# Causal linear attention followed by a top-2 mixture of eight experts

A Trainium2 kernel in raw Bass, and a series of changes to it. Each change is traced through the code, then its result is given.

The kernel takes 2048 tokens in four slices of four 128-token chunks. For each slice PE projects and forms 16 head-group outputs, ACT and DVE move and scale PSUM results, and DVE keeps the running `state`. Pool normalises and adds biases, and the attention output is added into the residual through PSUM bank 7. The second norm and the gate choose two experts per token; Pool scatters the rows of `yr` into `ybuf`, from which SP loads 128-row blocks for the expert matmuls, and Pool scatters the weighted results into `zbuf`. Every engine has its own instruction stream, and only counted semaphores order the streams.

## The inputs

The reference program's inputs, by name, type and shape:

~~~text
L0_attn_x: float32 [1, 2048, 128]
L0_attn_Wq: float32 [128, 1024]
L0_attn_bq: float32 [1024]
L0_attn_Wk: float32 [128, 1024]
L0_attn_bk: float32 [1024]
L0_attn_Wv: float32 [128, 1024]
L0_attn_bv: float32 [1024]
L0_attn_Wo: float32 [1024, 128]
L0_attn_bo: float32 [128]
L0_ffn_gate_w: float32 [128, 8]
L0_ffn_w1: float32 [8, 128, 512]
L0_ffn_b1: float32 [8, 512]
L0_ffn_w2: float32 [8, 512, 128]
L0_ffn_b2: float32 [8, 128]
~~~

## The kernel

This version passes the check below. Parts that the changes do not touch are left out, as marked.

~~~python
import math
from contextlib import ExitStack
import numpy as np
import concourse.bass as bass
from concourse import mybir
ALU = mybir.AluOpType
ACT = mybir.ActivationFunctionType
AX = mybir.AxisListType
F32 = mybir.dt.float32
F32R = mybir.dt.float32r
U32 = mybir.dt.uint32
I32 = mybir.dt.int32
P = 128
T, D = 2048, 128
H, DH = 16, 64
HD = H * DH
E, F = 8, 512
EPS = 1e-5
DEN_MIN = 1e-6
NC = T // P
SC = 4
NS = NC // SC
ST = SC * P
NP = H // 2
VW = DH + 1
CS = 2 * VW
GH = 4
NG = H // GH
FB = F // P
QK_JOBS = 2 * NP
V_JOBS = 2 * SC
K_JOBS = 2 * SC
GROUPS = SC * NG
PH = 2 * GH
PAIRS = GROUPS // 2
V_AT = {2 * _m + 2: _m for _m in range(V_JOBS - 1)}
K_ORDER = ((0, 0), (1, 0), (2, 0), (0, 1), (1, 1), (2, 1), (3, 0), (3, 1))
K_AT = {6: 0, 8: 1, 10: 2, 11: 3, 12: 4, 14: 5, 15: 6}
COMB_AT, BIAS_AT, BIAS_AFTER = 7, 9, 4
OT_AT, WO_AT, YT_AT, GATE_AT = 3, 5, 11, 14
STATS_AFTER, NORM_AFTER, NORMED_AFTER, YLOW_AFTER, BEST_AFTER = 1, 2, 3, 5, 6
TB = P
UNITS = tuple((i, range(SC)) for i in range(NS - 1)) + ((NS - 1, range(2)), (NS - 1, range(2, SC)))
NU = len(UNITS)
def full_after(tokens):
    return -(-(2 * tokens - E * (TB - 1)) // TB)
TABLES = (2, 4)
FIRST = (0, full_after(T - SC * P))
NB = (2 * T + E * (TB - 1)) // TB
COUNT = (FIRST[1], NB - FIRST[1])
PITCH = 2 * T
PLACES = E * PITCH - T
ROW = D + 16
QC = E * T // TB
BR = T // P
ROWS_AT = ((0, 2), (1, 3), (2, 5), (3, 6), (4, 7), (5, 9), (6, 10), (7, 11))
RESULTS_AT = {3: (0, 1), 4: (2,), 8: (3, 4), 9: (5,), 10: (6, 7), 11: (8,), 12: (9, 10), 13: (11,), 14: (12, 13)}
LATE_ROWS_AT = {1: ((NU - 2, 2),), 2: ((NU - 2, 3),), 5: ((NU - 1, 0), (NU - 1, 1)), 6: ((NU - 1, 2),), 7: ((NU - 1, 3),)}
PACED = 14
ONE_Q, FULL_Q, START_Q, E_Q, AT_Q = 48, 56, 57, 58, 59
YR, ZR, WR, XR = 10, 8, 6, 4
def moe_block(nc, x, Wq, bq, Wk, bk, Wv, bv, Wo, bo, gate_w, w1, b1, w2, b2,
              c_rot, c_pair, c_ident, c_small, c_tri, c_ids, out, ybuf, zbuf):
    with ExitStack() as ctx:
        def sb(name, shape, dt=F32):
            return ctx.enter_context(nc.sbuf_tensor(name, shape, dt))
        def sem(name):
            return ctx.enter_context(nc.semaphore(name))
        ps = ctx.enter_context(nc.psum_tensor("ps", [P, 8, 512], F32))
# ... lines 70 to 141 left out
        def sb_attn(name, shape, dt=F32):
            return attn.enter_context(nc.sbuf_tensor(name, shape, dt))
        W = sb_attn("W", [P, 6, HD], F32R)
# ... lines 145 to 265 left out
        def _(sp):
            xv = x.rearrange("a (c p) d -> p (a c) d", p=P)
            sp.dma_start(x_sb[:, 0:SC, :], xv[:, 0:SC, :]).then_inc(x_in[0], 16)
            sp.dma_start(w_in[1], Wk).then_inc(wl_in[1], 16)
            sp.dma_start(ident[:], c_ident).then_inc(brow_in, 16)
            sp.dma_start(w_in[2], Wv).then_inc(wl_in[2], 16)
            sp.dma_start(rot[:], c_rot.rearrange("p (a c) -> p a c", a=4)).then_inc(row_in, 16)
            sp.dma_start(bv_all[:], bv.rearrange("(a n) -> a n", a=1).broadcast_to([P, HD])).then_inc(row_in, 16)
            sp.dma_start(gate_sb[:], gate_w).then_inc(row_in, 16)
            sp.dma_start(w_in[0], Wq).then_inc(wl_in[0], 16)
            for c in range(SC):
                sp.dma_start(pair[:, c, :], c_pair[:, c, :]).then_inc(pair_in[c], 16)
            sp.dma_start(bo_all[:], bo.rearrange("(a n) -> a n", a=1).broadcast_to([P, D])).then_inc(c_in, 16)
            for k in range(1, NS):
                sp.dma_start(x_sb[:, k * SC:(k + 1) * SC, :], xv[:, k * SC:(k + 1) * SC, :]).then_inc(x_in[k], 16)
            sp.wait_ge(memsets, 2)
            sp.dma_start(b2_sb[0:E, :], b2).then_inc(c_in, 16)
            sp.dma_start(small[:], c_small).then_inc(c_in, 16)
            sp.dma_start(wo_sb[:], Wo.rearrange("(b p) n -> p b n", p=P)).then_inc(c_in, 16)
            sp.dma_start(on[:, 1, 0:4, :], c_tri.rearrange("p s (h d) -> p (s h) d", d=DH)).then_inc(tri_in, 16)
            sp.dma_start(ids[:], c_ids).then_inc(tri_in, 16)
            def pair_in_next(i, c):
                sp.wait_ge(am_ok, i * PAIRS + (c + 1) * 2)
                sp.dma_start(pair[:, c, :], c_pair[:, (i + 1) * SC + c, :]).then_inc(pair_in[c], 16)
            def blank_next(e):
                sp.dma_start(ybuf[e * PITCH:e * PITCH + T, :].rearrange("(p s) w -> p (s w)", p=P),
                             blank[:].rearrange("p s w -> p (s w)")).then_inc(blank_out, 16)
            sp.wait_ge(memsets, 6)
            for e in range(2):
# ... lines 295 to 299 left out
            for e in range(6, E):
                sp.wait_ge(big_ps, QK_JOBS + 2 + 6 * (e - 6))
                blank_next(e)
            sp.dma_start(ybuf[PLACES:PLACES + TB, :], blank[:, 0, :]).then_inc(blank_out, 16)
            for e in range(E):
                sp.dma_start(b1q[e * QC // E:(e + 1) * QC // E, :], b1[e:e + 1, :].broadcast_to([QC // E, F])
# ... lines 306 to 314 left out
            def load_block(b):
                if b >= YR:
                    sp.wait_ge(z_out[(b - YR) % ZR], 16 * ((b - YR) // ZR + 1))
                at = sp.value_load(tab[0:1, 1, b:b + 1], min_val=0, max_val=PLACES)
                sp.dma_start(yb[b % YR][:], ybuf[bass.ds(at, TB), :]).then_inc(yb_in[b % YR], 16)
                if b >= WR:
                    sp.wait_ge(h_ps, 2 * (b - WR) + 2)
                sp.dma_start(w1b[b % WR][:], w1[bass.ds(at // PITCH, 1), :, :].rearrange("e p n -> p (e n)")
                             ).then_inc(w1_in[b % WR], 16)
            def unit_landed(u):
                sp.wait_ge(y_out[u], 16 * 2 * len(UNITS[u][1]))
            for u in range(TABLES[0] + 1):
                unit_landed(u)
# ... lines 328 to 338 left out
            for k in range(ZR):
                sp.wait_ge(z_out[k], 16 * len(range(k, NB, ZR)))
            for k in range(NS):
                sp.dma_start(zin[:, 0, k * SC:(k + 1) * SC, :], zv[:, 0, k * SC:(k + 1) * SC, :]).then_inc(zin_in[k], 16)
            for k in (1, 3):
                sp.wait_ge(out_ok, k + 1)
                sp.dma_start(ov[:, k * SC:(k + 1) * SC, :], acc[:, k * SC:(k + 1) * SC, :]).then_inc(stored, 16)
            sp.wait_ge(stored, 16 * NS)
        @block.gpsimd
        def _(pool):
            pool.memset(neg_half[:], -0.5).then_inc(memsets, 1)
            pool.memset(b2_sb[:], 0.0).then_inc(memsets, 1)
            pool.memset(combT[:], 0.0).then_inc(memsets, 1)
            pool.wait_ge(memsets, 1)
            def first_root(k):
                pool.wait_ge(var1, k + 1)
                pool.tensor_tensor(rstd[:, k * SC:(k + 1) * SC], veps[:, k * SC:(k + 1) * SC],
                                   neg_half[:, 0:SC], ALU.pow).then_inc(rstd1_ok, 1)
            first_root(0)
            pool.memset(state[:], 0.0).then_inc(memsets, 1)
            pool.memset(blank[:], 0.0).then_inc(memsets, 1)
            pool.wait_ge(memsets, 5)
            pool.memset(blank[:, :, D:D + 1].bitcast(U32), 0xFFFF).then_inc(memsets, 1)
            for k in range(1, NS):
                first_root(k)
            def normalise(i, c):
                pool.wait_ge(rden_ok, i * SC + c + 1)
                if c >= 2:
                    pool.wait_ge(oT_ps, i * 2 * SC + 2 * (c - 1))
                pool.tensor_tensor(on[:, c % 2, :, :], tcs[:, c % 2, :, 0:DH],
                                   rden[:, c % 2, :, None].broadcast_to([P, H, DH]), ALU.mult
                                   ).then_inc(on_ok, 1)
            def open_residual(i):
                pool.wait_ge(xh_ok, (i + 1) * SC)
                tile = x_sb[:, i * SC:(i + 1) * SC, :]
                pool.tensor_tensor(tile, tile, bo_all[:, None, :].broadcast_to([P, SC, D]), ALU.add).then_inc(x2_open, 1)
            def normed(i):
                for c in range(SC):
                    k = i * SC + c
                    pool.tensor_scalar(xh[:, c, :], x_sb[:, k, :], mv[:, k, 0:1], rstd[:, k:k + 1],
                                       ALU.subtract, ALU.mult).then_inc(xh_ok, 1)
            def root(u):
                n = len(UNITS[u][1])
                pool.wait_ge(var2, u + 1)
                pool.tensor_tensor(rstd2[:, 0:n], veps2[:, 0:n], neg_half[:, 0:n], ALU.pow).then_inc(rstd2_ok, 1)
            def second_rows(u):
                i, cs = UNITS[u]
                here = slice(cs[0], cs[-1] + 1)
                if 1 <= u <= NS - 1:
                    pool.wait_ge(y_out[u - 1], 16 * 2 * SC)
                pool.tensor_copy(yr[:, :, here, D].bitcast(U32), ids[:, :, i * SC + cs[0]:i * SC + cs[-1] + 1])
                pool.wait_ge(yh_ok, u + 1)
                pool.tensor_copy(yr[:, 1, here, 0:D], yr[:, 0, here, 0:D]).then_inc(rows_ok, 1)
            def rows_out(u, m):
                cs = UNITS[u][1]
                if m == 0:
                    pool.wait_ge(rows_ok, u + 1)
                    pool.wait_ge(slot_ok, u + 1)
                    pool.wait_ge(wts_ok, u + 1)
                    if u == 0:
                        pool.wait_ge(blank_out, 16 * (E + 1))
                k, c = m // len(cs), cs[m % len(cs)]
                pool.indirect_dma_start(ybuf, bass.IndirectOffsetOnAxis(ap=slot[:, k, c:c + 1], axis=0),
                                        yr[:, k, c, :], None).then_inc(y_out[u], 16)
            def rows_paced(i, c):
                for m, groups in ROWS_AT:
                    if groups // NG == c:
                        pool.wait_ge(st_ok, i * GROUPS + groups)
                        rows_out(i - 1, m)
            def attention(i):
                if i >= 1:
                    root(i - 1)
                    second_rows(i - 1)
                for c in range(SC):
                    if i >= 1 and c < 2:
                        pool.wait_ge(oT_ps, (i - 1) * 2 * SC + 2 * (c + SC - 1))
                    if i == 0 and c == 1:
                        pool.wait_ge(tri_ok, 1)
                    if c == 0:
                        if i == 0:
                            pool.wait_ge(c_in, 16 * 4)
                        open_residual(i)
                    if i >= 1:
                        rows_paced(i, c)
                    normalise(i, c)
                    if c == 0 and i + 1 < NS:
                        if i == 0:
                            pool.wait_ge(mv1_ok, NS)
                            pool.wait_ge(rstd1_ok, NS)
                        pool.wait_ge(xT_ps, i + 1)
                        normed(i + 1)
                    if i == NS - 1 and c == 2:
                        root(NS - 1)
            def results_out(b):
                if b >= PACED:
                    pool.wait_ge(z_ok, b + 1)
                pool.indirect_dma_start(zbuf, bass.IndirectOffsetOnAxis(ap=yb[b % YR][:, D:D + 1].bitcast(U32), axis=0),
                                        z[:, b % ZR, :], None, bounds_check=2 * T - 1, oob_is_err=False).then_inc(z_out[b % ZR], 16)
            for i in range(NS):
                attention(i)
            second_rows(NS - 1)
            root(NS)
            rows_out(NS - 1, 0)
            rows_out(NS - 1, 1)
            for k in range(1, PACED + 1):
                pool.wait_ge(z_ok, k)
                for u, m in LATE_ROWS_AT.get(k, ()):
                    rows_out(u, m)
                for b in RESULTS_AT.get(k, ()):
                    results_out(b)
                if k == 2:
                    second_rows(NS)
            for b in range(PACED, NB):
                results_out(b)
        @block.scalar
        def _(act):
            act.dma_start(brows[0:NP, :], bq.rearrange("(r p) -> r p", p=P)).then_inc(brow_in, 16)
            act.dma_start(brows[NP:2 * NP, :], bk.rearrange("(r p) -> r p", p=P)).then_inc(brow_in, 16)
            act.wait_ge(memsets, 1)
            act.activation(warm[:], neg_half[:, 0:1], ACT.Gelu)
            for k in (1, 2, 0):
                act.wait_ge(wl_in[k], 16)
                act.activation(w_hi[k][:], w_in[k], ACT.Copy).then_inc(whi_ok, 1)
                if k == 1:
                    act.wait_ge(bT_ps, 1)
                    act.activation(bcols[:], ps[:, 7, 0:2 * NP], ACT.Copy).then_inc(bT_ok, 1)
                    act.wait_ge(xT_ps, 1)
                    act.activation(xT_hi[:], ps[:, 6, :], ACT.Copy).then_inc(xThi_ok, 1)
            act.wait_ge(row_in, 16 * 3)
            act.activation(gate_hi[:], gate_sb[:], ACT.Copy).then_inc(whi_ok, 1)
            act.wait_ge(bT_ok, 1)
            def turn_out(i, c):
                for half in range(2):
                    act.wait_ge(oT_ps, i * 2 * SC + 2 * c + half + 1)
                    act.activation(oT[:, c % 2, half * 4:half * 4 + 4, :],
                                   ps[:, 6 + half, :].rearrange("p (a b) -> p a b", b=P), ACT.Copy
                                   ).then_inc(oT_ok, 1)
            def front(i, tail):
                def keys(m):
                    act.wait_ge(kn_ps, i * K_JOBS + m + 1)
                    c, half = K_ORDER[m]
                    act.activation(kn[:, c, half * 512:half * 512 + 512], ps[:, 5, :], ACT.Copy).then_inc(kn_ok, 1)
                for j in range(QK_JOBS):
                    if j in K_AT:
                        keys(K_AT[j])
                    dst = (kT if j < NP else qT)[:, j % NP, :]
                    col = (NP if j < NP else 0) + j % NP
                    act.wait_ge(big_ps, i * QK_JOBS + j + 1)
                    act.activation(dst, ps[:, j % 4, :], ACT.Relu, bias=bcols[:, col:col + 1]).then_inc(big_ok, 1)
                    if tail and j == OT_AT:
                        turn_out(i - 1, SC - 1)
                    if tail and j == YT_AT:
                        y_turned(i - 1, 6)
                    if i >= 2 and j == COMB_AT:
                        comb_turned(i - 2)
                keys(K_JOBS - 1)
            def y_turned(u, bank):
                n = len(UNITS[u][1]) * P
                act.wait_ge(yT_ps, u + 1)
                act.activation(yT_hi[:, 0:n], ps[:, bank, 0:n], ACT.Copy).then_inc(yThi_ok, 1)
            def share(u):
                cs = UNITS[u][1]
                act.wait_ge(gap_ok, u + 1)
                act.activation(th[:, cs[0]:cs[-1] + 1], gap[:, cs[0]:cs[-1] + 1], ACT.Tanh, scale=0.5).then_inc(th_ok, 1)
            def x_turned(i):
                act.wait_ge(xT_ps, i + 1)
                act.activation(xT_hi[:], ps[:, 6, :], ACT.Copy).then_inc(xThi_ok, 1)
            def comb_turned(i):
                act.wait_ge(cT_ps, i + 1)
                if i >= 1:
                    act.wait_ge(b2_ps, i)
                act.wait_ge(memsets, 4)
                act.activation(combT[0:E, :, :], ps[0:E, 7, :].rearrange("p (a b) -> p a b", b=P), ACT.Copy).then_inc(cT_ok, 1)
            def out_sums(i, n):
                act.wait_ge(o_ps, i * GROUPS + n + 1)
                if n == 0:
                    act.wait_ge(v_rot, i * V_JOBS + V_JOBS)
                if n >= 2:
                    act.wait_ge(tcs_ok, i * GROUPS + n - 1)
                act.activation(os[:, n % 2, :, 0:CS], ps[:, 2 + 2 * (n % 2):4 + 2 * (n % 2), CS:2 * CS],
                               ACT.Copy).then_inc(os_ok, 1)
            def attention(i, tail):
                for n in range(GROUPS - 2):
                    c, g = n // NG, n % NG
                    if g == 2 and c >= 1:
                        turn_out(i, c - 1)
                    out_sums(i, n)
                    if tail and n == 1:
                        share(i - 1)
                    if i == 0 and n == 1:
                        act.wait_ge(tri_in, 16 * 2)
                        act.activation(tri[:].rearrange("p s (h d) -> p (s h) d", d=DH), on[:, 1, 0:4, :], ACT.Copy
                                       ).then_inc(tri_ok, 1)
                    if n == GROUPS - 5 and i + 1 < NS:
                        x_turned(i + 1)
                turn_out(i, SC - 2)
            def last_pair(i):
                out_sums(i, GROUPS - 2)
                out_sums(i, GROUPS - 1)
# ... lines 538 to 573 left out
            for k in range(ZR):
                act.wait_ge(z_out[k], 16 * len(range(k, NB, ZR)))
            for k in range(NS):
                act.dma_start(zin[:, 1, k * SC:(k + 1) * SC, :], zv[:, 1, k * SC:(k + 1) * SC, :]).then_inc(zin_in[k], 16)
# ... lines 578 to 581 left out
        def _(dve):
            def norm1_stats(k):
                dve.wait_ge(x_in[k], 16)
                for c in range(k * SC, (k + 1) * SC):
                    last = dve.bn_stats(st6[:, c, :], x_sb[:, c, :])
                last.then_inc(bn1_ok, 1)
                dve.wait_ge(bn1_ok, k + 1)
                for c in range(k * SC, (k + 1) * SC):
                    last = dve.bn_aggr(mv[:, c, :], st6[:, c, :])
                last.then_inc(mv1_ok, 1)
                dve.wait_ge(mv1_ok, k + 1)
                dve.tensor_scalar(veps[:, k * SC:(k + 1) * SC], mv[:, k * SC:(k + 1) * SC, 1], EPS, None, ALU.add
                                  ).then_inc(var1, 1)
            def normed(i):
                for c in range(SC):
                    dve.tensor_scalar(xh[:, c, :], x_sb[:, i * SC + c, :],
                                      mv[:, i * SC + c, 0:1], rstd[:, i * SC + c:i * SC + c + 1],
                                      ALU.subtract, ALU.mult).then_inc(xh_ok, 1)
            def low_half(k, count):
                dve.wait_ge(whi_ok, count)
                dve.tensor_tensor(w_lo[k][:], w_in[k], f32(w_hi[k][:]), ALU.subtract).then_inc(wlo_ok, 1)
            def angles(i):
                dve.tensor_copy(cs4[:], rot[:, :, i * SC:(i + 1) * SC]).then_inc(cs_ok, 1)
            def x_low(i):
                dve.wait_ge(xThi_ok, i + 1)
                dve.tensor_tensor(xT_lo[:], ps[:, 6, :], f32(xT_hi[:]), ALU.subtract).then_inc(xTlo_ok, 1)
            def ones_columns(i):
                dve.wait_ge(cs_ok, i + 1)
                for c in range(SC):
                    for s in range(2):
                        last = dve.tensor_copy(vcs[:, c, :, s, DH], cs4[:, s, c:c + 1].broadcast_to([P, H]))
                last.then_inc(vone, 1)
# ... lines 614 to 627 left out
            def front(i, tail):
                angles(i)
                ones_columns(i)
                for m in range(V_JOBS):
                    if m == V_JOBS - 1:
                        if not tail:
                            dve.wait_ge(c_in, 16 * 4)
                        masked(i, 0)
                    if not tail and 4 <= m < NS + 3:
                        norm1_stats(m - 3)
                    values(i, m, tail)
                    if not tail and m == 0:
                        low_half(0, 3)
                        dve.wait_ge(whi_ok, 4)
                        dve.tensor_tensor(gate_lo[:], gate_sb[:], f32(gate_hi[:]), ALU.subtract).then_inc(wlo_ok, 1)
                    if tail and m == STATS_AFTER:
                        norm2_stats(i - 1)
                    if tail and m == NORM_AFTER:
                        norm2(i - 1)
                    if tail and m == NORMED_AFTER:
                        normed2(i - 1)
                    if i >= 2 and m == BIAS_AFTER:
                        open_sum(i - 2)
                    if tail and m == YLOW_AFTER:
                        y_low(i - 1)
                    if tail and m == BEST_AFTER:
                        best_two(i - 1)
# ... lines 655 to 664 left out
            def taken(i, n, opening=False):
                c, g = n // NG, n % NG
                if g == 0 and c >= 2:
                    dve.wait_ge(on_ok, i * SC + c - 1)
                dve.wait_ge(os_ok, i * GROUPS + n + 1)
                ob = ps[:, 2 + 2 * (n % 2):4 + 2 * (n % 2), 0:CS]
                dve.tensor_tensor(state[:, 2 * g:2 * g + 2, :], ps[:, 2 + 2 * (n % 2):4 + 2 * (n % 2), 2 * CS:3 * CS],
                                  state[:, 2 * g:2 * g + 2, :], ALU.add).then_inc(st_ok, 1)
                taker = tcs[:, c % 2, g * GH:(g + 1) * GH, :].rearrange("p (r b) v -> p r (b v)", r=2)
                if opening:
                    dve.tensor_copy(taker, ob).then_inc(tcs_ok, 1)
                else:
                    dve.scalar_tensor_tensor(out=taker, in0=os[:, n % 2, :, 0:CS], scalar=cs4[:, 2, c:c + 1],
                                             in1=ob, op0=ALU.mult, op1=ALU.add).then_inc(tcs_ok, 1)
                if g == NG - 1:
                    dve.wait_ge(tcs_ok, i * GROUPS + n + 1)
                    dve.tensor_scalar(dmax[:, c % 2, :], tcs[:, c % 2, :, DH], cs4[:, 3, c:c + 1], None, ALU.max
                                      ).then_inc(dmax_ok, 1)
                    dve.wait_ge(dmax_ok, i * SC + c + 1)
                    dve.reciprocal(rden[:, c % 2, :], dmax[:, c % 2, :]).then_inc(rden_ok, 1)
            def residual(i, c, count=1):
                dve.wait_ge(wo_ps, i * SC + c + count)
                tile = acc[:, i * SC + c:i * SC + c + count, :]
                dve.tensor_tensor(tile, ps[:, 7, 0:count * D].rearrange("p (c d) -> p c d", d=D), tile, ALU.add
                                  ).then_inc(x2_ok, count)
# ... lines 690 to 716 left out
            def y_low(u, bank=6):
                n = len(UNITS[u][1]) * P
                dve.wait_ge(yThi_ok, u + 1)
                dve.tensor_tensor(yT_lo[:, 0:n], ps[:, bank, 0:n], f32(yT_hi[:, 0:n]), ALU.subtract).then_inc(yTlo_ok, 1)
            def best_two(u, bank=7):
                cs = UNITS[u][1]
# ... lines 723 to 730 left out
                dve.wait_ge(top_ok, u + 1)
                dve.tensor_tensor(gap[:, here], top[:, here, 0], top[:, here, 1], ALU.subtract).then_inc(gap_ok, 1)
                for c in cs:
                    last = dve.max_index(idx[:, c, :], top[:, c, :], lg[:, c, :])
# ... lines 735 to 746 left out
            def shares(u):
                cs = UNITS[u][1]
                here = slice(cs[0], cs[-1] + 1)
                wts = yr[:, :, here, D + 1]
                dve.wait_ge(th_ok, u + 1)
                dve.tensor_scalar(wts[:, 0, :], th[:, here], 0.5, 0.5, ALU.mult, ALU.add)
                dve.tensor_scalar(wts[:, 1, :], th[:, here], -0.5, 0.5, ALU.mult, ALU.add).then_inc(wts_ok, 1)
            def combine(i):
                dve.wait_ge(wts_ok, i + 1 if i < NS - 1 else NU)
                if i >= 1:
                    dve.wait_ge(cT_ps, i)
                dve.tensor_tensor(hotw[:], hot[:], yr[:, :, :, D + 1][:, :, :, None].broadcast_to([P, 2, SC, E]), ALU.mult
                                  ).then_inc(hotw_ok, 1)
                dve.wait_ge(hotw_ok, i + 1)
                dve.tensor_tensor(comb[:], hotw[:, 0, :, :], hotw[:, 1, :, :], ALU.add).then_inc(comb_ok, 1)
            def places(u, bank=6):
                cs = UNITS[u][1]
                n, here = len(cs), slice(cs[0], cs[-1] + 1)
                dve.wait_ge(rank_ps, u + 1)
                dve.wait_ge(cnt_ok, u + 1)
                dve.tensor_tensor(pos[:, here, :], ps[:, bank, 0:n * E].rearrange("p (c e) -> p c e", e=E),
                                  cnt[:, None, :].broadcast_to([P, n, E]), ALU.add).then_inc(pos_ok, 1)
                dve.wait_ge(pos_ok, u + 1)
                dve.tensor_tensor(cnt[:], ps[:, bank, n * E:n * E + E], cnt[:], ALU.add).then_inc(cnt_ok, 1)
                dve.tensor_tensor(sel[:, :, here, :], hot[:, :, here, :],
                                  pos[:, None, here, :].broadcast_to([P, 2, n, E]), ALU.mult).then_inc(sel_ok, 1)
                dve.wait_ge(sel_ok, u + 1)
                if 1 <= u <= NS - 1:
                    dve.wait_ge(y_out[u - 1], 16 * 2 * SC)
                with nc.allow_low_precision(reason="whole numbers below 2**24"):
                    dve.tensor_reduce(slot[:, :, here], sel[:, :, here, :], AX.X, ALU.add).then_inc(slot_ok, 1)
            def full_blocks(t):
                last = t == len(TABLES) - 1
                dve.wait_ge(cnt_ok, TABLES[t] + 2)
                dve.tensor_tensor(nq8[:], cnt[0:QC, :], small[0:QC, ONE_Q:ONE_Q + E], ALU.mult).then_inc(nq8_ok, 1)
                dve.wait_ge(nq8_ok, t + 1)
                dve.tensor_reduce(nq[:], nq8[:], AX.X, ALU.add).then_inc(nq_ok, 1)
                dve.wait_ge(nq_ok, t + 1)
                dve.wait_ge(free_ok, t + 1)
                at = START_Q if last else FULL_Q
                dve.scalar_tensor_tensor(out=ex[t][:], in0=nq[:].broadcast_to([QC, 2]), scalar=small[0:QC, at:at + 1],
                                         in1=free[:], op0=ALU.is_gt if last else ALU.is_ge, op1=ALU.mult
                                         ).then_inc(ex_ok, 1)
            def match_blocks(t, bank=7):
                n = COUNT[t]
                dve.wait_ge(pre_ps, t + 1)
                if t < len(TABLES) - 1:
                    dve.scalar_tensor_tensor(out=early[:], in0=ps[0:QC, bank, 256:258], scalar=float(n), in1=f32(ex[t][:]),
                                             op0=ALU.is_lt, op1=ALU.mult).then_inc(early_ok, 1)
                    dve.wait_ge(early_ok, t + 1)
                    dve.tensor_tensor(free[:], free[:], early[:], ALU.subtract).then_inc(free_ok, 1)
                dve.scalar_tensor_tensor(out=match[:, 0:n], in0=small[0:QC, 0:n], scalar=ps[0:QC, bank, 256:257],
                                         in1=f32(ex[t][:, 0:1]).broadcast_to([QC, n]),
                                         op0=ALU.is_equal, op1=ALU.mult).then_inc(match_ok, 1)
            def table(t, bank=7):
                n, at = COUNT[t], FIRST[t]
# ... lines 803 to 807 left out
            def open_sum(i, bank=7):
                dve.wait_ge(b2_ps, i + 1)
                tile = acc[:, i * SC:(i + 1) * SC, :]
                dve.tensor_tensor(tile, ps[:, bank, :].rearrange("p (c d) -> p c d", d=D), tile, ALU.add
                                  ).then_inc(acc0_ok, 1)
            def finish(i):
                taken(i, GROUPS - 2)
                taken(i, GROUPS - 1)
                residual(i, SC - 2)
            def attention(i, tail):
                for p in range(1, PAIRS):
                    masked(i, p)
                    if p % 2 == 1 and p > 4:
                        if p == 5:
                            dve.wait_ge(x2_open, i + 1)
                        if i == NS - 1:
                            residual(i, p // 2 - 2)
                        elif p == 7:
                            residual(i, 0, 2)
                    if tail and p == 1:
                        places(i - 1)
                    if i == NS - 1 and p == 5:
                        match_blocks(0)
                    if i == NS - 1 and p == 6:
                        table(0)
                    if i == NS - 1 and p == PAIRS - 1:
                        norm2_stats(i)
                        norm2(i)
                    for n in (2 * p - 2, 2 * p - 1):
                        taken(i, n, opening=not tail and n < NG)
                        if i == NS - 1 and n == GROUPS - 4:
                            normed2(i)
                    if tail and p == 1:
                        shares(i - 1)
                        combine(i - 1)
                    if i == NS - 1 and p == 2:
                        full_blocks(0)
                    if p == 6 and i + 1 < NS:
                        x_low(i + 1)
            norm1_stats(0)
            dve.wait_ge(rstd1_ok, 1)
            normed(0)
            low_half(1, 1)
            x_low(0)
            low_half(2, 2)
            dve.wait_ge(row_in, 16 * 3)
            front(0, False)
            dve.wait_ge(memsets, 4)
            attention(0, False)
            for i in range(1, NS):
                finish(i - 1)
                if i == 1:
                    dve.tensor_copy(cnt[:], small[:, 40:48]).then_inc(cnt_ok, 1)
                    dve.memset(yr[:, :, :, D + 2:ROW], 0.0)
                    dve.memset(free[:], 1.0).then_inc(free_ok, 1)
                front(i, True)
                attention(i, True)
            def first_rows():
                dve.wait_ge(xT_ps, NS + 1)
                dve.tensor_copy(xb[:, 0:2, :], ps[:, 6, 0:2 * P].rearrange("p (b r) -> p b r", b=2)).then_inc(xb_ok, 2)
            def block_rows(b):
                dve.wait_ge(xb_ps, b - 1)
                dve.tensor_copy(xb[:, b % XR, :], ps[:, 5, b % 2 * P:b % 2 * P + P]).then_inc(xb_ok, 1)
            def weighed(b):
                dve.wait_ge(z_ps, b + 1)
                if b >= ZR:
                    dve.wait_ge(z_out[b % ZR], 16 * (b // ZR))
                dve.tensor_scalar(z[:, b % ZR, :], ps[:, 4, 0:D], yb[b % YR][:, D + 1:D + 2], None, ALU.mult
                                  ).then_inc(z_ok, 1)
            def add_results(k):
                dve.wait_ge(zin_in[k], 32)
                tile = acc[:, k * SC:(k + 1) * SC, :]
                dve.tensor_tensor(tile, tile, zin[:, 0, k * SC:(k + 1) * SC, :], ALU.add).then_inc(sum_ok, 1)
                dve.wait_ge(sum_ok, k + 1)
                dve.tensor_tensor(tile, tile, zin[:, 1, k * SC:(k + 1) * SC, :], ALU.add).then_inc(out_ok, 1)
# ... lines 883 to 931 left out
        def _(pe):
            mm = pe.matmul
            def split3(o, a, b, part_a, part_b):
                mm(o, part_a(a[0]), part_b(b[0]), start=True, stop=False)
                mm(o, part_a(a[0]), part_b(b[1]), start=False, stop=False)
                return mm(o, part_a(a[1]), part_b(b[0]), start=False, stop=True)
            def turn_x(i):
                for c in range(SC):
                    pe.wait_ge(xh_ok, i * SC + c + 1)
                    last = pe.transpose(ps[:, 6, c * P:(c + 1) * P], xh[:, c, :], ident[:])
                last.then_inc(xT_ps, 1)
            def front(i, tail):
                pe.wait_ge(xThi_ok, i + 1)
# ... lines 945 to 964 left out
                def keys(m):
                    c, half = K_ORDER[m]
                    if m == 0:
                        pe.wait_ge(big_ok, i * QK_JOBS + NP // 2)
                    elif half == 1:
                        pe.wait_ge(big_ok, i * QK_JOBS + NP)
                    if m >= 1:
                        pe.wait_ge(kn_ok, i * K_JOBS + m)
# ... lines 973 to 975 left out
                for j in range(QK_JOBS):
                    if tail and j == 2:
                        pe.wait_ge(tcs_ok, i * GROUPS)
                    if j in K_AT:
                        keys(K_AT[j])
# ... lines 981 to 1017 left out
            def before(i, n):
# ... lines 1019 to 1022 left out
                if n >= 2:
                    pe.wait_ge(tcs_ok, i * GROUPS + n - 1)
                if c >= 1:
                    pe.wait_ge(st_ok, i * GROUPS + n - NG + 1)
                for q in range(2):
                    for r in range(2):
# ... lines 1029 to 1033 left out
            def within(i, n, opening):
# ... lines 1035 to 1039 left out
                if opening and n >= 2:
                    pe.wait_ge(tcs_ok, i * GROUPS + n - 1)
                if g == 0:
                    pe.wait_ge(v_rot, i * V_JOBS + 2 * c + 2)
# ... lines 1044 to 1059 left out
            def outputs(i, p, opening=False):
                for n in (2 * p, 2 * p + 1):
                    if not opening:
                        before(i, n)
                for n in (2 * p, 2 * p + 1):
                    within(i, n, opening)
            def turn_out(i, c):
                pe.wait_ge(on_ok, i * SC + c + 1)
                for half in range(2):
                    if half == 1 and c >= (1 if i == NS - 1 else 2):
                        pe.wait_ge(x2_ok, i * SC + c)
                    for q in range(4):
                        pr = half * 4 + q
                        last = pe.transpose(ps[:, 6 + half, q * P:(q + 1) * P],
                                            on[:, c % 2, 2 * pr:2 * pr + 2, :].rearrange("p h d -> p (h d)"),
                                            ident[:])
                    last.then_inc(oT_ps, 1)
            def project(i, c):
                pe.wait_ge(oT_ok, i * 2 * SC + 2 * c + 2)
                at = D if c == 1 and i < NS - 1 else 0
                for pr in range(NP):
                    last = mm(ps[:, 7, at:at + D], oT[:, c % 2, pr, :], wo_sb[:, pr, :], start=(pr == 0), stop=(pr == NP - 1))
                last.then_inc(wo_ps, 1)
            def turn_y(u, bank=6):
                pe.wait_ge(yh_ok, u + 1)
                for m, c in enumerate(UNITS[u][1]):
                    last = pe.transpose(ps[:, bank, m * P:(m + 1) * P], yr[:, 0, c, 0:D], ident[:])
                last.then_inc(yT_ps, 1)
            def gate(u, bank=7):
                pe.wait_ge(yThi_ok, u + 1)
                pe.wait_ge(yTlo_ok, u + 1)
# ... lines 1091 to 1094 left out
            def turn_comb(i):
                pe.wait_ge(comb_ok, i + 1)
                for c in range(SC):
                    last = pe.transpose(ps[0:E, 7, c * P:(c + 1) * P], comb[:, c, :], ident[:])
                last.then_inc(cT_ps, 1)
            def biases(i):
                pe.wait_ge(cT_ok, i + 1)
                for c in range(SC):
                    last = mm(ps[:, 7, c * D:(c + 1) * D], combT[:, c, :], b2_sb[:], start=True, stop=True)
                last.then_inc(b2_ps, 1)
# ... lines 1105 to 1116 left out
            def blocks_before(t, bank=7):
                pe.wait_ge(ex_ok, t + 1)
                mm(ps[0:QC, bank, 256:258], tri[0:QC, 0, 0:QC], ex[t][:], start=True, stop=True,
                   skip_group_check=True).then_inc(pre_ps, 1)
# ... lines 1121 to 1131 left out
            def first_rows():
                for b in range(2):
                    pe.wait_ge(yb_in[b], 16)
                    last = pe.transpose(ps[:, 6, b * P:b * P + P], yb[b][:, 0:D], ident[:])
                last.then_inc(xT_ps, 1)
            def attention(i, tail):
                for p in range(1, PAIRS + 1):
                    if p < PAIRS:
                        scores(i, p)
                    if i == NS - 1 and p == 6:
                        pe.wait_ge(oT_ok, i * 2 * SC + 4)
                        block_table(0)
                    if i == NS - 1 and p == PAIRS:
                        pe.wait_ge(oT_ok, i * 2 * SC + 2 * (SC - 2) + 1)
                        first_rows()
                        pe.wait_ge(oT_ok, i * 2 * SC + 2 * (SC - 1))
                        turn_y(i, 7)
                    outputs(i, p - 1, opening=not tail and p <= 2)
                    if p % 2 == 1 and p >= 3:
                        if p == 3 and tail:
                            pe.wait_ge(cnt_ok, i + 1)
                        if p == 5 and i == NS - 1:
                            pe.wait_ge(match_ok, 1)
                        if p == PAIRS - 1 and i + 1 < NS:
                            pe.wait_ge(xThi_ok, i + 2)
                            pe.wait_ge(xTlo_ok, i + 2)
                        turn_out(i, p // 2 - 1)
                    if p % 2 == 0 and p >= 4:
                        if i == NS - 1 and p == 4:
                            pe.wait_ge(oT_ok, i * 2 * SC + 2)
                            blocks_before(0)
                        if i == NS - 1 and p == 6:
                            pe.wait_ge(tab_ok, 1)
                        if i == NS - 1 and p == PAIRS:
                            pe.wait_ge(yTlo_ok, NS)
                        if i < NS - 1 and p == 6:
                            pe.wait_ge(oT_ok, i * 2 * SC + 4)
                            project(i, 0)
                        if i == NS - 1 or p >= 6:
                            project(i, p // 2 - 2)
                    if p == PAIRS - 2 and i + 1 < NS:
                        pe.wait_ge(oT_ok, i * 2 * SC + 3)
                        turn_x(i + 1)
            pe.wait_ge(brow_in, 16 * 3)
            pe.transpose(ps[:, 7, 0:2 * NP], brows[:], ident[0:2 * NP, 0:2 * NP]
                         ).then_inc(bT_ps, 1)
            turn_x(0)
            pe.wait_ge(bT_ok, 1)
            pe.wait_ge(whi_ok, 1)
# ... lines 1181 to 1186 left out
            def block_rows(b):
                pe.wait_ge(yb_in[b % YR], 16 * (b // YR) + 16)
                if b == 2:
                    pe.wait_ge(tcs_ok, NS * GROUPS)
                    pe.wait_ge(st_ok, NS * GROUPS)
                    pe.wait_ge(lg_ok, NS)
                if b >= 3:
                    pe.wait_ge(xb_ok, b)
                pe.transpose(ps[:, 5, b % 2 * P:b % 2 * P + P], yb[b % YR][:, 0:D], ident[:]).then_inc(xb_ps, 1)
            def hidden(b):
# ... lines 1197 to 1200 left out
                if b == 1:
                    pe.wait_ge(tcs_ok, NS * GROUPS)
                    pe.wait_ge(st_ok, NS * GROUPS)
                for f in range(FB):
                    if f % 2 == 0 and b >= 2:
# ... lines 1206 to 1210 left out
            def down(b):
# ... lines 1212 to 1214 left out
                if b >= 1:
                    pe.wait_ge(z_ok, b)
                for f in range(FB):
                    if f % 2 == 0:
# ... lines 1219 to 1222 left out
            def step(b):
                if b + 2 < NB:
                    block_rows(b + 2)
                if b + 1 < NB:
                    hidden(b + 1)
                down(b)
            pe.wait_ge(tab_ok, 1)
            hidden(0)
            pe.wait_ge(tcs_ok, NS * GROUPS)
            pe.wait_ge(st_ok, NS * GROUPS)
            gate(NS - 1, 5)
            turn_out(NS - 1, SC - 1)
# ... lines 1235 to 1247 left out
            step(5)
            pe.wait_ge(cnt_ok, NU)
            blocks_before(1, 6)
            step(6)
# ... lines 1252 to 1265 left out
_INS = ["L0_attn_x", "L0_attn_Wq", "L0_attn_bq", "L0_attn_Wk", "L0_attn_bk", "L0_attn_Wv", "L0_attn_bv",
# ... lines 1267 to 1291 left out
def heads_in_blocks(a):
    parts = a.reshape(-1, NG, 2, 2, DH).transpose(0, 1, 3, 2, 4)
    return np.ascontiguousarray(parts).reshape(a.shape)
def kernel(**inputs):
# ... lines 1296 to 1302 left out
    args = [nc.dram_tensor(n, a.shape, mybir.dt.from_np(a.dtype), kind="ExternalInput").ap()
            for n, a in arrays.items()]
    out = nc.dram_tensor("out", (1, T, D), F32, kind="ExternalOutput").ap()
    ybuf = nc.dram_tensor("ybuf", (PLACES + TB, ROW), F32).ap()
    zbuf = nc.dram_tensor("zbuf", (2 * T, D), F32).ap()
# ... lines 1308 to 1311 left out
~~~

## The check

Each version is built for the chip and then run in the instruction-level simulator with its race detector on. The run must end, and the outputs must be finite and agree with the reference within bounds. A version can fail by a data race (a PSUM bank conflict among them), a semaphore race, a deadlock, NaN or inf, wrong values, a read of memory that it has not written, or a refusal by the build. The simulator fills memory that was never written with NaN and refuses most reads of bytes that still belong to an earlier tile.

## Change 1, to the kernel above

This one passes the check and is taken as given; some later changes start from it.

~~~diff
--- before.py
+++ after.py
@@ -53,10 +53,7 @@
 ROW = D + 16
 QC = E * T // TB
 BR = T // P
-ROWS_AT = ((0, 2), (1, 3), (2, 5), (3, 6), (4, 7), (5, 9), (6, 10), (7, 11))
-RESULTS_AT = {3: (0, 1), 4: (2,), 8: (3, 4), 9: (5,), 10: (6, 7), 11: (8,), 12: (9, 10), 13: (11,), 14: (12, 13)}
-LATE_ROWS_AT = {1: ((NU - 2, 2),), 2: ((NU - 2, 3),), 5: ((NU - 1, 0), (NU - 1, 1)), 6: ((NU - 1, 2),), 7: ((NU - 1, 3),)}
-PACED = 14
+SPREAD = ((0, 4), (4, 8))
 ONE_Q, FULL_Q, START_Q, E_Q, AT_Q = 48, 56, 57, 58, 59
 YR, ZR, WR, XR = 10, 8, 6, 4
 def moe_block(nc, x, Wq, bq, Wk, bk, Wv, bv, Wo, bo, gate_w, w1, b1, w2, b2,
@@ -400,11 +397,6 @@
                 k, c = m // len(cs), cs[m % len(cs)]
                 pool.indirect_dma_start(ybuf, bass.IndirectOffsetOnAxis(ap=slot[:, k, c:c + 1], axis=0),
                                         yr[:, k, c, :], None).then_inc(y_out[u], 16)
-            def rows_paced(i, c):
-                for m, groups in ROWS_AT:
-                    if groups // NG == c:
-                        pool.wait_ge(st_ok, i * GROUPS + groups)
-                        rows_out(i - 1, m)
             def attention(i):
                 if i >= 1:
                     root(i - 1)
@@ -418,37 +410,28 @@
                         if i == 0:
                             pool.wait_ge(c_in, 16 * 4)
                         open_residual(i)
-                    if i >= 1:
-                        rows_paced(i, c)
                     normalise(i, c)
-                    if c == 0 and i + 1 < NS:
-                        if i == 0:
-                            pool.wait_ge(mv1_ok, NS)
-                            pool.wait_ge(rstd1_ok, NS)
-                        pool.wait_ge(xT_ps, i + 1)
-                        normed(i + 1)
                     if i == NS - 1 and c == 2:
                         root(NS - 1)
+                    if i >= 1 and c < len(SPREAD):
+                        for m in range(*SPREAD[c]):
+                            rows_out(i - 1, m)
             def results_out(b):
-                if b >= PACED:
-                    pool.wait_ge(z_ok, b + 1)
+                pool.wait_ge(z_ok, b + 1)
                 pool.indirect_dma_start(zbuf, bass.IndirectOffsetOnAxis(ap=yb[b % YR][:, D:D + 1].bitcast(U32), axis=0),
                                         z[:, b % ZR, :], None, bounds_check=2 * T - 1, oob_is_err=False).then_inc(z_out[b % ZR], 16)
             for i in range(NS):
                 attention(i)
             second_rows(NS - 1)
             root(NS)
-            rows_out(NS - 1, 0)
-            rows_out(NS - 1, 1)
-            for k in range(1, PACED + 1):
-                pool.wait_ge(z_ok, k)
-                for u, m in LATE_ROWS_AT.get(k, ()):
-                    rows_out(u, m)
-                for b in RESULTS_AT.get(k, ()):
-                    results_out(b)
-                if k == 2:
-                    second_rows(NS)
-            for b in range(PACED, NB):
+            for m in range(4):
+                rows_out(NS - 1, m)
+            second_rows(NS)
+            for b in range(3):
+                results_out(b)
+            for m in range(4):
+                rows_out(NS, m)
+            for b in range(3, NB):
                 results_out(b)
         @block.scalar
         def _(act):
@@ -820,10 +803,7 @@
                     if p % 2 == 1 and p > 4:
                         if p == 5:
                             dve.wait_ge(x2_open, i + 1)
-                        if i == NS - 1:
-                            residual(i, p // 2 - 2)
-                        elif p == 7:
-                            residual(i, 0, 2)
+                        residual(i, p // 2 - 2)
                     if tail and p == 1:
                         places(i - 1)
                     if i == NS - 1 and p == 5:
@@ -842,6 +822,10 @@
                         combine(i - 1)
                     if i == NS - 1 and p == 2:
                         full_blocks(0)
+                    if p == 4 and i + 1 < NS:
+                        if not tail:
+                            dve.wait_ge(rstd1_ok, NS)
+                        normed(i + 1)
                     if p == 6 and i + 1 < NS:
                         x_low(i + 1)
             norm1_stats(0)
@@ -1066,7 +1050,7 @@
             def turn_out(i, c):
                 pe.wait_ge(on_ok, i * SC + c + 1)
                 for half in range(2):
-                    if half == 1 and c >= (1 if i == NS - 1 else 2):
+                    if half == 1 and c >= 1:
                         pe.wait_ge(x2_ok, i * SC + c)
                     for q in range(4):
                         pr = half * 4 + q
@@ -1076,9 +1060,8 @@
                     last.then_inc(oT_ps, 1)
             def project(i, c):
                 pe.wait_ge(oT_ok, i * 2 * SC + 2 * c + 2)
-                at = D if c == 1 and i < NS - 1 else 0
                 for pr in range(NP):
-                    last = mm(ps[:, 7, at:at + D], oT[:, c % 2, pr, :], wo_sb[:, pr, :], start=(pr == 0), stop=(pr == NP - 1))
+                    last = mm(ps[:, 7, 0:D], oT[:, c % 2, pr, :], wo_sb[:, pr, :], start=(pr == 0), stop=(pr == NP - 1))
                 last.then_inc(wo_ps, 1)
             def turn_y(u, bank=6):
                 pe.wait_ge(yh_ok, u + 1)
@@ -1164,11 +1147,7 @@
                             pe.wait_ge(tab_ok, 1)
                         if i == NS - 1 and p == PAIRS:
                             pe.wait_ge(yTlo_ok, NS)
-                        if i < NS - 1 and p == 6:
-                            pe.wait_ge(oT_ok, i * 2 * SC + 4)
-                            project(i, 0)
-                        if i == NS - 1 or p >= 6:
-                            project(i, p // 2 - 2)
+                        project(i, p // 2 - 2)
                     if p == PAIRS - 2 and i + 1 < NS:
                         pe.wait_ge(oT_ok, i * 2 * SC + 3)
                         turn_x(i + 1)
~~~

## Change 2, on top of change 1

~~~diff
--- before.py
+++ after.py
@@ -50,7 +50,7 @@
 COUNT = (FIRST[1], NB - FIRST[1])
 PITCH = 2 * T
 PLACES = E * PITCH - T
-ROW = D + 16
+ROW = D + 2
 QC = E * T // TB
 BR = T // P
 SPREAD = ((0, 4), (4, 8))
@@ -275,7 +275,7 @@
             sp.dma_start(bo_all[:], bo.rearrange("(a n) -> a n", a=1).broadcast_to([P, D])).then_inc(c_in, 16)
             for k in range(1, NS):
                 sp.dma_start(x_sb[:, k * SC:(k + 1) * SC, :], xv[:, k * SC:(k + 1) * SC, :]).then_inc(x_in[k], 16)
-            sp.wait_ge(memsets, 2)
+            sp.wait_ge(memsets, 4)
             sp.dma_start(b2_sb[0:E, :], b2).then_inc(c_in, 16)
             sp.dma_start(small[:], c_small).then_inc(c_in, 16)
             sp.dma_start(wo_sb[:], Wo.rearrange("(b p) n -> p b n", p=P)).then_inc(c_in, 16)
@@ -344,20 +344,17 @@
         @block.gpsimd
         def _(pool):
             pool.memset(neg_half[:], -0.5).then_inc(memsets, 1)
+            pool.memset(state[:], 0.0).then_inc(memsets, 1)
             pool.memset(b2_sb[:], 0.0).then_inc(memsets, 1)
             pool.memset(combT[:], 0.0).then_inc(memsets, 1)
-            pool.wait_ge(memsets, 1)
-            def first_root(k):
+            pool.memset(blank[:], 0.0).then_inc(memsets, 1)
+            pool.wait_ge(memsets, 5)
+            pool.memset(blank[:, :, D:D + 1].bitcast(U32), 0xFFFF).then_inc(memsets, 1)
+            pool.wait_ge(memsets, 2)
+            for k in range(NS):
                 pool.wait_ge(var1, k + 1)
                 pool.tensor_tensor(rstd[:, k * SC:(k + 1) * SC], veps[:, k * SC:(k + 1) * SC],
                                    neg_half[:, 0:SC], ALU.pow).then_inc(rstd1_ok, 1)
-            first_root(0)
-            pool.memset(state[:], 0.0).then_inc(memsets, 1)
-            pool.memset(blank[:], 0.0).then_inc(memsets, 1)
-            pool.wait_ge(memsets, 5)
-            pool.memset(blank[:, :, D:D + 1].bitcast(U32), 0xFFFF).then_inc(memsets, 1)
-            for k in range(1, NS):
-                first_root(k)
             def normalise(i, c):
                 pool.wait_ge(rden_ok, i * SC + c + 1)
                 if c >= 2:
@@ -369,11 +366,6 @@
                 pool.wait_ge(xh_ok, (i + 1) * SC)
                 tile = x_sb[:, i * SC:(i + 1) * SC, :]
                 pool.tensor_tensor(tile, tile, bo_all[:, None, :].broadcast_to([P, SC, D]), ALU.add).then_inc(x2_open, 1)
-            def normed(i):
-                for c in range(SC):
-                    k = i * SC + c
-                    pool.tensor_scalar(xh[:, c, :], x_sb[:, k, :], mv[:, k, 0:1], rstd[:, k:k + 1],
-                                       ALU.subtract, ALU.mult).then_inc(xh_ok, 1)
             def root(u):
                 n = len(UNITS[u][1])
                 pool.wait_ge(var2, u + 1)
@@ -842,7 +834,6 @@
                 finish(i - 1)
                 if i == 1:
                     dve.tensor_copy(cnt[:], small[:, 40:48]).then_inc(cnt_ok, 1)
-                    dve.memset(yr[:, :, :, D + 2:ROW], 0.0)
                     dve.memset(free[:], 1.0).then_inc(free_ok, 1)
                 front(i, True)
                 attention(i, True)
~~~

The change shortens `ROW` to `D + 2`, drops the `yr` padding memset and Pool's `normed`, and reorders Pool's memsets ahead of all first roots. Two things are to be checked: whether every wait on `memsets` has a threshold that covers the buffer its engine then uses, and whether every column of a `yr` row is written before `rows_out` sends it.

Pool now raises `memsets` in the order `neg_half` 1, `state` 2, `b2_sb` 3, `combT` 4, `blank` 5 and the `0xFFFF` column 6. ACT waits for 1 before it reads `neg_half`, and for 4 in `comb_turned` before it writes `combT`. SP waits for 4 before its DMA into `b2_sb` and for 6 before it sends `blank`. DVE waits for 4 before `attention(0, False)`, which adds into `state`. Pool itself waits for 5 before it rewrites a column of `blank`, which also covers `neg_half` for the roots. The Trainium skill's GPSIMD Engine Reference has each core work through its instructions in order and an instruction complete when all eight cores are done, so a count of n covers the first n memsets.

`ROW` is 130, so a row of `yr` has columns 0 to 129. `second_rows` writes column `D` of both copies and copies `0:D` from copy 0 to copy 1 after `yh_ok`; `shares` writes `D + 1` of both. `rows_out` at `m == 0` waits `rows_ok` and `wts_ok` at u + 1. The dropped memset would cover `D + 2:ROW`, an empty range.

Verdict: it passes the check.

Result: the version passed the check.

## Change 3, on top of change 1

This one passes the check and is taken as given; a later change starts from it.

~~~diff
--- before.py
+++ after.py
@@ -369,11 +369,6 @@
                 pool.wait_ge(xh_ok, (i + 1) * SC)
                 tile = x_sb[:, i * SC:(i + 1) * SC, :]
                 pool.tensor_tensor(tile, tile, bo_all[:, None, :].broadcast_to([P, SC, D]), ALU.add).then_inc(x2_open, 1)
-            def normed(i):
-                for c in range(SC):
-                    k = i * SC + c
-                    pool.tensor_scalar(xh[:, c, :], x_sb[:, k, :], mv[:, k, 0:1], rstd[:, k:k + 1],
-                                       ALU.subtract, ALU.mult).then_inc(xh_ok, 1)
             def root(u):
                 n = len(UNITS[u][1])
                 pool.wait_ge(var2, u + 1)
~~~

## Change 4, on top of change 2

~~~diff
--- before.py
+++ after.py
@@ -828,7 +828,7 @@
             low_half(2, 2)
             dve.wait_ge(row_in, 16 * 3)
             front(0, False)
-            dve.wait_ge(memsets, 4)
+            dve.wait_ge(memsets, 2)
             attention(0, False)
             for i in range(1, NS):
                 finish(i - 1)
~~~

The change lowers DVE's wait on `memsets` before `attention(0, False)` from 4 to 2. Two things are to be checked: whether a `memsets` count of 2 implies that Pool's memset of `state` has completed, and whether nothing else that DVE touches from `attention(0, False)` onward relies on the memsets of `b2_sb` or `combT` through this wait.

In the version it starts from, Pool's first two memsets are `pool.memset(neg_half[:], -0.5)` and `pool.memset(state[:], 0.0)`, each raising `memsets` by 1; `b2_sb` and `combT` follow. Each Pool core takes its instructions in order, and an instruction completes when all eight cores are done, so a count of 2 stands for a finished `state`. Besides, `front(0, False)` has DVE wait `c_in` at 64. One of the four DMAs behind those 64 fills `b2_sb`, and SP issues it after `sp.wait_ge(memsets, 4)`. The count is therefore already 4 when DVE reaches the lowered wait.

From there on, `taken` reads and writes `state`. `combT` is written by ACT in `comb_turned`, behind its own `act.wait_ge(memsets, 4)`. PE reads `combT` and `b2_sb` in `biases(i)` after `cT_ok`. That count follows `comb_turned`, which follows `turn_comb` and DVE's `combine`, all later than DVE's `c_in` wait. `blank` leaves behind SP's own wait at 6.

Verdict: it passes the check.

Result: the version passed the check.

## Change 5, on top of change 3

~~~diff
--- before.py
+++ after.py
@@ -50,7 +50,7 @@
 COUNT = (FIRST[1], NB - FIRST[1])
 PITCH = 2 * T
 PLACES = E * PITCH - T
-ROW = D + 16
+ROW = D + 2
 QC = E * T // TB
 BR = T // P
 SPREAD = ((0, 4), (4, 8))
@@ -837,7 +837,6 @@
                 finish(i - 1)
                 if i == 1:
                     dve.tensor_copy(cnt[:], small[:, 40:48]).then_inc(cnt_ok, 1)
-                    dve.memset(yr[:, :, :, D + 2:ROW], 0.0)
                     dve.memset(free[:], 1.0).then_inc(free_ok, 1)
                 front(i, True)
                 attention(i, True)
~~~

The change shortens `ROW` from `D + 16` to `D + 2` and removes the DVE memset of the `yr` columns past `D + 1`. Two things are to be checked: whether columns `D` and `D + 1` of `yr` are both written before `rows_out` sends a row, and whether every access to `ybuf`, `blank` and `yb` stays within the shorter row.

`second_rows(u)` writes column `D` of both copies from `ids`. The next Pool copy, after `yh_ok` at u + 1, fills `0:D` of copy 1 from copy 0 and raises `rows_ok`. `shares(u)` writes column `D + 1` of both copies, and its second write raises `wts_ok`. `rows_out(u, 0)` waits both counts at u + 1, and the unit's other sends follow it on Pool's queue. With `ROW` at 130 a row is columns 0 to 129, so these writes, with the `0:D` of copy 0 that `yh_ok` stands for, fill it. The removed memset covered `D + 2:ROW`, now an empty range, and carried no increment.

`ybuf` is declared `(PLACES + TB, ROW)`. `blank_next` and `load_block` move whole rows, so both sides narrow together. Row numbers do not contain `ROW`: `blank_next(7)` ends at 7 * 4096 + 2048 = 30720, which is `PLACES`, and `load_block` reads `TB` rows from at most `PLACES`. The column subscripts are `D:D + 1` on `blank`, and `0:D`, `D:D + 1` and `D + 1:D + 2` on `yb`; the highest column is 129.

Verdict: it passes the check.

Result: the version passed the check.
